# A change to a kernel

A Trainium2 kernel in Tile for eight cores. Each change is traced through the code before it is run; then its result is given, and at the end why.

## The inputs

From the reference program:

~~~python
kernel_name = 'mk_decoder_postln_d1_seqx_r8_e80d7c'
~~~

The reference program's inputs, by name, type and shape, before any split over the cores:

~~~text
x: bfloat16 [8, 256, 128]
ctx_1024: bfloat16 [8, 256, 128]
L0_attn_ln_scale: bfloat16 [128]
L0_attn_ln_bias: bfloat16 [128]
L0_attn_qkv_kernel: bfloat16 [128, 3, 1024]
L0_attn_out_kernel: bfloat16 [1024, 128]
L0_xattn_Wq: bfloat16 [128, 128]
L0_xattn_Wk: bfloat16 [128, 128]
L0_xattn_Wv: bfloat16 [128, 128]
L0_xattn_gru_wih: bfloat16 [384, 128]
L0_xattn_gru_whh: bfloat16 [384, 128]
L0_xattn_gru_bih: bfloat16 [384]
L0_xattn_gru_bhh: bfloat16 [384]
L0_xattn_slot_norm_w: bfloat16 [128]
L0_xattn_input_norm_w: bfloat16 [128]
L0_ffn_w_g: bfloat16 [128, 8]
L0_ffn_c_fc: bfloat16 [8, 128, 512]
L0_ffn_c_proj: bfloat16 [8, 512, 128]
~~~

## The kernel

This version passes the check below.

~~~python
from contextlib import ExitStack
import ml_dtypes
import numpy as np
from concourse import bass, mybir
from concourse.replica_groups import get_cc_xor_peer_info
BF = mybir.dt.bfloat16
F32 = mybir.dt.float32
FR = mybir.dt.float32r
U32 = mybir.dt.uint32
A = mybir.AluOpType
ACT = mybir.ActivationFunctionType
X = mybir.AxisListType.X
SH = ("core_a", "core_b", "hbm")
def input_shard_spec():
    return {"x": (None, SH, None), "ctx_1024": (SH, None, None)}
def _consts():
    q = np.arange(128)
    grp = (q % 32) // 8
    s = q % 8
    k = np.arange(32)
    ml = np.zeros((128, 128), np.float32)
    mr = np.zeros((128, 32), np.float32)
    for b in range(4):
        ml[b] = grp == b
        mr[b] = np.where(k // 8 == b, 0.0, -1e10)
    for a in range(8):
        ml[4 + a] = s == a
        mr[4 + a] = np.where(k % 8 <= a, 0.0, -1e10)
    mr = np.tile(np.repeat(mr, 8, axis=1), (1, 2))
    strict = (q[:, None] < q[None, :]).astype(np.float32)
    incl = (q[:, None] <= q[None, :]).astype(np.float32)
    brow = np.zeros((128, 128), np.float32)
    brow[:2] = 1.0
    e = np.zeros((128, 2), np.float32)
    e[0] = np.float32(ml_dtypes.bfloat16(1e-6))
    e[1] = np.float32(1e-6) - e[0]
    return np.concatenate([ml, mr, strict, incl, brow, e], axis=1).astype(ml_dtypes.bfloat16)
def kernel(tc, ins, outs):
    nc = tc.nc
    out = outs[0]
    V, S, G, T = nc.vector, nc.scalar, nc.gpsimd, nc.tensor
    i = {k.replace("L0_", ""): v for k, v in ins.items()}
    ctab = nc.inline_tensor(_consts(), name="ctab")
    with tc.sbuf_pool(name="w", bufs=1) as wp, ExitStack() as es:
        pools = ExitStack()
        es.enter_context(pools)
        pp = pools.enter_context(tc.psum_pool(name="ps", bufs=4))
        pd = pools.enter_context(tc.psum_pool(name="pd", bufs=2))
        def sb(shape, dt, name):
            return wp.tile(shape, dt, name=name)
        def ps(name, dt=F32):
            return pp.tile([128, 512 if dt == F32 else 1024], dt, name=name, tag="ps")
        def ps2(name):
            return pd.tile([128, 2, 512], F32, name=name, tag="pd")
        sched = tc.manual_schedule(engines={mybir.EngineType.PE, mybir.EngineType.Activation, mybir.EngineType.DVE, mybir.EngineType.Pool})
        sched.__enter__()
        ARS, LNEXP, EXP, GELU = "abs_reciprocal_sqrt_and_small", "natural_log_exp_and_others", "exp_and_others", "gelu_and_others"
        S.preload_act_table_set(ARS)
        epst = sb([128, 3], F32, "epst")
        for n, v in enumerate((1e-6, 1e-5, 64e-5)):
            V.memset(epst[:, n:n + 1], v)
        xs = sb([128, 2, 128], BF, "xs")
        nc.sync.dma_start(out=xs[:], in_=i["x"].rearrange("s (p t) d -> (s p) t d", t=2))
        cb = sb([128, 1026], BF, "cb")
        idn = sb([128, 128], BF, "idn")
        mL, mR = cb[:, 0:128], cb[:, 128:640]
        strict, incl, brow, epsr = cb[:, 640:768], cb[:, 768:896], cb[:, 896:1024], cb[:, 1024:1026]
        lnr = [sb([2, 128], BF, f"lnr{n}") for n in range(2)]
        lnv = sb([128, 4], F32, "lnv")
        def lnload(n, e=G):
            nm = ["attn_ln_scale", "attn_ln_bias", "xattn_slot_norm_w", "xattn_input_norm_w"][n]
            e.dma_start(out=lnr[n // 2][n % 2:n % 2 + 1, :], in_=i[nm].rearrange("(o p) -> o p", o=1))
        lnload(0)
        lnload(1, nc.sync)
        wqkv = sb([128, 3, 1024], BF, "wqkv")
        for n in range(3):
            if n == 2:
                nc.sync.dma_start(out=cb[:], in_=ctab[:, :])
            nc.sync.dma_start(out=wqkv[:, n], in_=i["attn_qkv_kernel"][:, n])
        ctx = sb([128, 2, 128], BF, "ctx")
        nc.sync.dma_start(out=ctx[:], in_=i["ctx_1024"].rearrange("o (p t) d -> (o p) t d", t=2))
        wo = sb([128, 8, 128], BF, "wo")
        nc.sync.dma_start(out=wo[:], in_=i["attn_out_kernel"].rearrange("(t p) d -> p t d", p=128))
        wi = sb([128, 6, 128], BF, "wi")
        nc.sync.dma_start(out=wi[:, 0:3], in_=i["xattn_gru_wih"].rearrange("(t p) d -> p t d", p=128))
        nc.sync.dma_start(out=wi[:, 3:6], in_=i["xattn_gru_whh"].rearrange("(t p) d -> p t d", p=128))
        fc = sb([128, 8, 512], BF, "fc")
        pj = sb([128, 8, 4, 128], BF, "pj")
        def ffn_load(h):
            S.dma_start(out=fc[:, 4 * h:4 * h + 4], in_=i["ffn_c_fc"][4 * h:4 * h + 4].rearrange("e d h -> d e h"))
            S.dma_start(out=pj[:, 4 * h:4 * h + 4].rearrange("p e t d -> p (e t) d"),
                        in_=i["ffn_c_proj"][4 * h:4 * h + 4].rearrange("e (t p) d -> p (e t) d", p=128))
        mhalf = sb([128, 2], F32, "mhalf")
        V.memset(mhalf[:], -0.5)
        V.memset(idn[:], 1.0)
        ones = sb([128, 512], BF, "ones")
        V.memset(ones[:], 1.0)
        brs = sb([1, 384], BF, "brs")
        bh = sb([128, 384], BF, "bh")
        V.memset(bh[:], 0.0)
        stepf = sb([8, 8], BF, "stepf")
        V.memset(stepf[:], 1.0)
        g = sb([128, 8, 2, 128], BF, "g")
        rhs2 = sb([8, 16], BF, "rhs2")
        V.memset(rhs2[:], 0.0)
        vw = sb([128, 2, 386], BF, "vw")
        V.memset(vw[:, :, 0:2], 1.0)
        pid = nc.vector.partition_id()
        G.affine_select(out=idn[:], in_=idn[:], pattern=[[1, 128]], compare_op=A.is_equal, fill=0.0, base=0, channel_multiplier=-1)
        iot = sb([128, 8], F32, "iot")
        G.iota(iot[:], pattern=[[1, 8]], base=0, channel_multiplier=0, allow_small_or_imprecise_dtypes=True)
        G.affine_select(out=stepf[:], in_=stepf[:], pattern=[[1, 8]], compare_op=A.is_gt, fill=0.0, base=0, channel_multiplier=-1)
        w3 = sb([128, 3, 128], BF, "w3")
        wg = sb([128, 8], BF, "wg")
        class LN:
            def __init__(self, src, name, eps, outt, lnexp=False):
                self.__dict__.update(src=src, name=name, eps=eps, outt=outt, lnexp=lnexp)
            def alloc(self):
                self.st = [sb([128, 6], F32, f"{self.name}st{t}") for t in range(2)]
                self.mv = sb([128, 2, 2], F32, f"{self.name}mv")
                self.ve = sb([128, 2], F32, f"{self.name}ve")
                self.r = sb([128, 2], F32, f"{self.name}r")
            def st1(self, t):
                V.bn_stats(out=self.st[t][:], in_=self.src[:, t])
            def ag(self, t):
                V.bn_aggr(out=self.mv[:, t], in_=self.st[t][:])
            def rstd(self):
                var = self.mv[:, :, 1]
                if self.lnexp:
                    S.activation(self.ve[:], var, ACT.Ln, bias=self.eps)
                    S.activation(self.r[:], self.ve[:], ACT.Exp, scale=-0.5)
                else:
                    S.activation(self.r[:], var, ACT.Abs_reciprocal_sqrt, bias=self.eps)
            def stats2(self):
                self.alloc()
                for f in (self.st1, self.ag):
                    for t in range(2):
                        f(t)
                self.rstd()
            def apply(self, t):
                V.tensor_scalar(self.outt[:, t], self.src[:, t], self.mv[:, t, 0:1], self.r[:, t:t + 1], op0=A.subtract, op1=A.mult)
        L = [ps2(f"L{hf}") for hf in range(2)]
        def heat(n, dst, c=512):
            for _ in range(n):
                T.matmul(dst[:, 0:c], lhsT=ones[:, 0:128], rhs=ones[:, 0:c], start=True, stop=True)
        heat(6, ps("warm"))
        xn = sb([128, 2, 128], BF, "xn")
        plv = ps("plv", BF)
        xT = sb([128, 2, 16, 8], BF, "xT")
        ln = LN(xs, "l0", epst[:, 0:1], xn)
        ln.stats2()
        S.preload_act_table_set(LNEXP)
        T.transpose(plv[:, 0:2], lnr[0][:], idn[0:2, 0:2])
        pv_ = []
        for t in range(2):
            ln.apply(t)
            p = ps(f"pxT{t}", BF)
            T.transpose(p[:, 0:128], xn[:, t], idn[:])
            pv_.append(p[:, 0:128].rearrange("p (s j) -> p j s", s=8))
        V.tensor_copy(lnv[:, 0:2], plv[:, 0:2])
        heat(2, L[0][:, 0])
        V.tensor_scalar(xT[:, 0], pv_[0], lnv[:, 0:1], lnv[:, 1:2], op0=A.mult, op1=A.add)
        S.activation(xT[:, 1], pv_[1], ACT.Identity, scale=lnv[:, 0:1], bias=lnv[:, 1:2])
        idr = sb([128, 128], FR, "idr")
        V.tensor_copy(idr[:], idn[:])
        epsf = sb([128, 2], F32, "epsf")
        V.tensor_copy(epsf[:], epsr)
        lnload(2)
        lnload(3)
        for n, nm in enumerate(["Wq", "Wk", "Wv"]):
            G.dma_start(out=w3[:, n], in_=i["xattn_" + nm][:, :])
        bih, bhh = i["xattn_gru_bih"], i["xattn_gru_bhh"]
        G.dma_start(out=brs[0:1, 0:384], in_=bih.rearrange("(o p) -> o p", o=1))
        G.dma_start(out=bh[0:1, :], in_=bhh.rearrange("(o p) -> o p", o=1))
        G.dma_start(out=wg[:], in_=i["ffn_w_g"][:, :])
        x1 = sb([128, 2, 128], BF, "x1")
        cnt_all = sb([8, 16], BF, "cnt_all")
        cnt = sb([1, 16], BF, "cnt")
        G.memset(g[:], 0.0)
        before = sb([8, 1], BF, "before")
        cc = es.enter_context(tc.collective(replica_groups=[list(range(8))], shared_outs=[x1[:], cnt_all[:], g[:]], sems=3))
        r1, r2, r3 = cc.sems
        xTf = xT[:].rearrange("p t j s -> p (t j s)")
        qT = sb([128, 8, 256], BF, "qT")
        kTa = sb([128, 8, 256], BF, "kTa")
        va = sb([128, 2, 1024], BF, "va")
        E = sb([128, 2, 2, 32, 8], BF, "E")
        En = sb([128, 2, 2, 32, 8], BF, "En")
        PT = sb([128, 2, 2, 8, 32], BF, "PT")
        nm = sb([128, 2, 2, 8], BF, "nm")
        sm = sb([128, 2, 2, 8], F32, "sm")
        rs = sb([128, 2, 2, 8], BF, "rs")
        def proj1(w, n, eng):
            p = ps("pqk")
            for m in range(2):
                T.matmul(p[:, m * 256:m * 256 + 256], lhsT=wqkv[:, w, (2 * n + m) * 128:(2 * n + m) * 128 + 128], rhs=xTf, start=True, stop=True)
            d = (qT, kTa)[w][:, 2 * n:2 * n + 2].rearrange("p a b -> p (a b)")
            if eng == "a":
                S.copy(d, p[:])
            else:
                V.tensor_copy(d, p[:])
        def linit(hf):
            for par in range(2):
                T.matmul(L[hf][:, par, 0:256], lhsT=mL, rhs=mR[:, 0:256], start=True, stop=False, skip_group_check=True)
        def proj_v(t, n):
            p = ps("pv")
            T.matmul(p[:], lhsT=xTf[:, t * 128:t * 128 + 128], rhs=wqkv[:, 2, n * 512:n * 512 + 512], start=True, stop=True)
            S.copy(va[:, t, n * 512:n * 512 + 512], p[:])
        def logits(hf):
            for h4 in range(4):
                for t in range(2):
                    for gq in range(4):
                        for par in range(2):
                            c = t * 128 + gq * 32
                            o = L[hf][32 * gq:32 * gq + 32, par, 0:256].rearrange("p (k u) -> p u k", u=8)
                            T.matmul(o[:, t * 4 + h4], lhsT=qT[64 * par:64 * par + 64, hf * 4 + h4, c:c + 32],
                                     rhs=kTa[64 * par:64 * par + 64, hf * 4 + h4, c:c + 32], start=False, stop=False,
                                     skip_group_check=True, tile_position=(64 * par, 32 * gq))
        def mx(hf):
            Lh = L[hf][:, :, 0:256]
            V.tensor_reduce(out=nm[:, hf], in_=Lh.rearrange("p a (k u) -> p a u k", u=8), axis=X, op=A.max, negate=True)
        def sub(hf):
            Lh = L[hf][:, :, 0:256]
            for par in range(2):
                T.matmul(Lh[:, par].rearrange("p (k u) -> p k u", u=8), lhsT=idn[:],
                         rhs=nm[:, hf, par].unsqueeze(1).to_broadcast([128, 32, 8]), start=False, stop=True, skip_group_check=True)
        def ex(hf):
            S.activation(E[:, hf].rearrange("p a k u -> p a (k u)"), L[hf][:, :, 0:256], ACT.Exp, scale=0.125)
        def nsum(hf):
            V.tensor_reduce(out=sm[:, hf], in_=E[:, hf].rearrange("p a k u -> p a u k"), axis=X, op=A.add)
        def norm(hf):
            with nc.allow_low_precision(reason="softmax weights are rounded to bf16"):
                V.reciprocal(rs[:, hf], sm[:, hf])
            for par in range(2):
                V.tensor_tensor(En[:, hf, par], E[:, hf, par], rs[:, hf, par].unsqueeze(1).to_broadcast([128, 32, 8]), op=A.mult)
            V.transpose(PT[:, hf].rearrange("p a u q -> p (a u) q"), En[:, hf].rearrange("p a k u -> p a u k"))
        cms = sb([128, 2], F32, "cms")
        cme = sb([128, 2], F32, "cme")
        cjunk = sb([128, 128], BF, "cjunk")
        ctn = sb([128, 2, 128], BF, "ctn")
        cr = sb([128, 2], F32, "cr")
        proj1(0, 0, "a")
        proj1(1, 0, "v")
        proj1(0, 1, "v")
        proj1(1, 1, "a")
        linit(0)
        proj1(0, 2, "a")
        for t in range(2):
            S.activation(cjunk[:], ctx[:, t], ACT.Square, scale=128 ** -0.5, accum_out=cms[:, t:t + 1])
        G.tensor_scalar(cme[:], cms[:], 1e-6, None, op0=A.add)
        G.tensor_tensor(cr[:], cme[:], mhalf[:], op=A.pow)
        for t in range(2):
            G.tensor_scalar(ctn[:, t], ctx[:, t], cr[:, t:t + 1], None, op0=A.mult)
        logits(0)
        mx(0)
        proj1(1, 2, "v")
        proj1(0, 3, "a")
        proj1(1, 3, "v")
        sub(0)
        ex(0)
        linit(1)
        proj_v(0, 0)
        ffn_load(0)
        logits(1)
        nsum(0)
        mx(1)
        proj_v(0, 1)
        proj_v(1, 0)
        sub(1)
        norm(0)
        ex(1)
        proj_v(1, 1)
        ffn_load(1)
        nsum(1)
        norm(1)
        pre = pd.tile([128, 2, 1024], BF, name="pre", tag="pd")
        for n in range(6):
            T.transpose(pre[:, 0, n * 128:n * 128 + 128], wi[:, n], idn[:])
        for t in range(2):
            T.transpose(pre[:, 1, t * 128:t * 128 + 128], ctn[:, t], idn[:])
        T.transpose(pre[:, 1, 256:258], lnr[1][:], idn[0:2, 0:2])
        wT = sb([128, 768], BF, "wT")
        S.copy(wT[:], pre[:, 0, 0:768])
        C = [ps(f"C{gq}") for gq in range(4)]
        cT = sb([128, 2, 2, 4, 8, 16], BF, "cT")
        def av(hf):
            for t in range(2):
                for h4 in range(4):
                    for par in range(2):
                        for gq in range(4):
                            o = ((hf * 2 + t) * 4 + h4) * 32
                            h = 2 * (hf * 4 + h4) + par
                            T.matmul(C[gq][64 * par:64 * par + 64, o:o + 32], lhsT=va[32 * gq:32 * gq + 32, t, h * 64:h * 64 + 64],
                                     rhs=PT[32 * gq:32 * gq + 32, hf, par, t * 4 + h4], start=True, stop=True,
                                     skip_group_check=True, tile_position=(32 * gq, 64 * par))
            for gq in range(4):
                d = cT[:, hf, :, :, :, 4 * gq:4 * gq + 4].rearrange("p t h s j -> p (t h) j s")
                sr = C[gq][:, hf * 256:hf * 256 + 256].rearrange("p (h j s) -> p h j s", h=8, j=4)
                if gq % 2 and hf == 1:
                    V.tensor_copy(d, sr)
                else:
                    S.copy(d, sr)
        av(0)
        pA = pd.tile([128, 2, 512], F32, name="pA", tag="pd")
        heat(1, pA[:, 1])
        T.matmul(pA[:, 0, 0:128], lhsT=w3[:, 1], rhs=w3[:, 0], start=True, stop=True)
        T.matmul(pA[:, 0, 128:512], lhsT=w3[:, 2], rhs=wT[:, 0:384], start=True, stop=True)
        heat(3, pA[:, 1])
        av(1)
        heat(1, pA[:, 1])
        AB = sb([128, 512], BF, "AB")
        S.copy(AB[:], pA[:, 0])
        V.tensor_copy(lnv[:, 2:4], pre[:, 1, 256:258])
        V.tensor_scalar(lnv[:, 2:3], lnv[:, 2:3], float(128 ** -0.5), None, op0=A.mult)
        pnT = sb([128, 256], BF, "pnT")
        S.activation(pnT[:], pre[:, 1, 0:256], ACT.Copy, scale=lnv[:, 3:4])
        y1 = sb([128, 2, 128], F32, "y1")
        x1s = sb([128, 2, 128], BF, "x1s")
        ln = LN(y1, "l1", epst[:, 1:2], x1s, lnexp=True)
        for t in range(2):
            p = ps("po")
            for hf in range(2):
                for h4 in range(4):
                    T.matmul(p[:, 0:128], lhsT=cT[:, hf, t, h4].rearrange("p s j -> p (s j)"), rhs=wo[:, hf * 4 + h4], start=hf + h4 == 0, stop=hf + h4 == 4)
            V.tensor_tensor(y1[:, t], p[:, 0:128], xs[:, t], op=A.add)
        ln.alloc()
        for f in (ln.st1, ln.ag):
            for t in range(2):
                f(t)
        pK = pd.tile([128, 2, 512], F32, name="pK", tag="pd")
        T.matmul(pK[:, 0, 0:256], lhsT=AB[:, 0:128], rhs=pnT[:], start=True, stop=True)
        kT = sb([128, 256], BF, "kT")
        S.activation(kT[:], pK[:, 0, 0:256], ACT.Copy, scale=lnv[:, 2:3])
        ln.rstd()
        S.preload_act_table_set(EXP)
        pvw = pd.tile([128, 2, 512], F32, name="pvw", tag="pd")
        for t in range(2):
            T.matmul(pvw[:, t, 0:384], lhsT=ones[0:1, 0:128], rhs=brs[0:1, 0:384], start=True, stop=False)
            T.matmul(pvw[:, t, 0:384], lhsT=pnT[:, t * 128:t * 128 + 128], rhs=AB[:, 128:512], start=False, stop=True)
        T.matmul(pK[:, 1, 0:384], lhsT=ones[0:1, 0:128], rhs=brs[0:1, 0:384], start=True, stop=True)
        heat(5, ps("hx"))
        ln.apply(0)
        ln.apply(1)
        n1 = cc.remote_dma_broadcast_einops(x1[:].rearrange("p t d -> p (t d)"), x1s[:].rearrange("p t d -> p (t d)"),
                                            remote_sem=r1, rearrange="R (S p) f -> S (R p) f")
        for t in range(2):
            S.copy(vw[:, t, 2:258], pvw[:, t, 0:256])
            S.activation(vw[:, t, 258:386], pvw[:, t, 256:384], ACT.Copy, scale=2.0)
        epsb = sb([128, 386], BF, "epsb")
        V.tensor_copy(epsb[:, 0:2], epsr)
        V.tensor_scalar(epsb[:, 2:258], pK[:, 1, 0:256], epsf[:, 0:1], None, op0=A.mult)
        V.tensor_scalar(epsb[:, 258:386], pK[:, 1, 256:384], epsf[:, 0:1], 2.0, op0=A.mult, op1=A.mult)
        V.tensor_copy(before[:], stepf[:, bass.ds(pid, 1)])
        pools.close()
        pp = pools.enter_context(tc.psum_pool(name="pt", bufs=7))
        wb = pools.enter_context(tc.psum_pool(name="pw", bufs=1))
        warm = wb.tile([128, 512], F32, name="warm2", tag="pw")
        cc.wait_inc(r1, n1, acquire=[x1[:]])
        h = [x1[:, t] for t in range(2)]
        junk = sb([128, 128], BF, "junk")
        y2 = sb([128, 2, 128], F32, "y2")
        x2 = sb([128, 2, 128], BF, "x2")
        ln = LN(y2, "l2", epst[:, 2:3], x2)
        ln.alloc()
        bhs = [bh] + [sb([128, 384], BF, f"bhs{k}") for k in range(2)]
        ms, r, ph = {}, {}, {}
        def rms(it, t):
            if t == 0:
                ms[it] = sb([128, 2], F32, f"ms{it}")
                r[it] = sb([128, 2], FR, f"r{it}")
            V.tensor_tensor_reduce(junk[:], h[t], h[t], 1.0 / 128, 1e-6 * 4 ** it, A.mult, A.add, ms[it][:, t:t + 1])
            G.tensor_tensor(r[it][:, t:t + 1], ms[it][:, t:t + 1], mhalf[:, 0:1], op=A.pow)
        def tr(it, t):
            if t == 0:
                ph[it] = [ps(f"phT{k}", BF) for k in range(2)]
            T.transpose(ph[it][t][:, 0:128], h[t], idn[:])
        for t in range(2):
            rms(0, t)
            tr(0, t)
        x18 = sb([128, 2, 128], F32, "x18")
        for k in range(2):
            G.tensor_tensor(bhs[k + 1][:], bhs[k][:], bhs[k][:], op=A.add)
        for it in range(3):
            n_ = f"i{it}"
            hT = sb([128, 256], BF, n_ + "hT")
            psc = [ps(f"psc{mt}") for mt in range(2)]
            for t in range(2):
                S.copy(hT[:, t * 128:t * 128 + 128], ph[it][t][:, 0:128])
                for mt in range(2):
                    T.matmul(psc[mt][:, t * 128:t * 128 + 128], lhsT=kT[:, mt * 128:mt * 128 + 128], rhs=hT[:, t * 128:t * 128 + 128], start=True, stop=True, skip_group_check=True)
                if t == 0:
                    heat(1, warm, 256)
            sc = sb([128, 512], F32, n_ + "sc")
            for mt in range(2):
                S.copy(sc[:, mt * 256:mt * 256 + 256], psc[mt][:, 0:256])
            prb = ps("prb")
            gh = sb([128, 2, 384], F32, n_ + "gh")
            pgh = [ps(f"pgh{t}") for t in range(2)]
            def ghm(t, a):
                if a == 0:
                    T.matmul(pgh[t][:, 0:384], lhsT=brow, rhs=bhs[it][:], start=True, stop=False, skip_group_check=True)
                else:
                    T.matmul(pgh[t][:, 0:384], lhsT=hT[:, t * 128:t * 128 + 128], rhs=wT[:, 384:768], start=False, stop=True, skip_group_check=True)
            ghm(0, 0)
            for t in range(2):
                T.matmul(prb[:, t * 128:t * 128 + 128], lhsT=r[it][:, t:t + 1].to_broadcast([128, 128]), rhs=idr[:], start=True, stop=True)
            ghm(0, 1)
            ghm(1, 0)
            ghm(1, 1)
            Em = sb([128, 2, 256], BF, n_ + "Em")
            zm = sb([128, 2], F32, n_ + "zm")
            rz = sb([128, 2], F32, n_ + "rz")
            Ep = sb([128, 2, 256], BF, n_ + "Ep")
            pg = [ps(f"pg{t}") for t in range(2)]
            for mt in range(2):
                mxt = sb([128, 2], F32, f"{n_}mx{mt}")
                ss = psc[mt][:, 0:256]
                V.tensor_tensor_reduce(ss, sc[:, mt * 256:mt * 256 + 256], prb[:, 0:256], 1.0, -3.0e38, A.mult, A.max, mxt[:, 0:1])
                V.tensor_scalar(mxt[:, 1:2], mxt[:, 0:1], -1.0, None, op0=A.mult)
                S.activation(Em[:, mt], ss, ACT.Exp, bias=mxt[:, 1:2], accum_out=zm[:, mt:mt + 1])
            for t in range(2):
                S.activation(gh[:, t], pgh[t][:, 0:384], ACT.Copy, scale=0.5 ** it)
            for mt in range(2):
                V.reciprocal(rz[:, mt:mt + 1], zm[:, mt:mt + 1])
                V.tensor_scalar(Ep[:, mt], Em[:, mt], rz[:, mt:mt + 1], None, op0=A.mult)
            for t in range(2):
                T.matmul(pg[t][:, 2:386], lhsT=brow, rhs=epsb[:, 2:386], start=True, stop=False, skip_group_check=True)
            heat(1, warm)
            for t in range(2):
                T.matmul(prb[:, 256 + t:257 + t], lhsT=brow, rhs=epsb[:, 0:1], start=t == 0, stop=False, skip_group_check=True)
            for mt in range(2):
                for t in range(2):
                    T.matmul(prb[:, 256 + t:257 + t], lhsT=Ep[:, mt, t * 128:t * 128 + 128], rhs=vw[:, mt, 0:1], start=False, stop=mt == 1, skip_group_check=True)
                for t in range(2):
                    T.matmul(pg[t][:, 2:386], lhsT=Ep[:, mt, t * 128:t * 128 + 128], rhs=vw[:, mt, 2:386], start=False, stop=mt == 1, skip_group_check=True)
            heat(8, warm)
            hn_ = [sb([128, 128], BF, f"{n_}h{t}") for t in range(2)]
            def two(c, dt, nm):
                return [sb([128, c], dt, f"{n_}{nm}{t}") for t in range(2)]
            tz, P, nn, om, nw, tzh = two(256, BF, "tz"), two(128, F32, "P"), two(128, BF, "nn"), two(128, BF, "om"), two(128, BF, "nw"), two(128, BF, "tzh")
            zh = two(128, BF if it < 2 else F32, "zh")
            de2 = sb([128, 2], F32, n_ + "de")
            de = [de2[:, t:t + 1] for t in range(2)]
            k2 = 2.0 ** it
            base = h
            if it == 2:
                S.activation(x18[:], x1[:], ACT.Copy, scale=8.0)
                for t in range(2):
                    G.tensor_tensor(x18[:, t], x18[:, t], h[t], op=A.add)
                base = [x18[:, t] for t in range(2)]
            V.reciprocal(de2[:], prb[:, 256:258])
            for t in range(2):
                V.scalar_tensor_tensor(pg[t][:, 2:258], pg[t][:, 2:258], de[t], gh[:, t, 0:256], op0=A.mult, op1=A.add)
                S.activation(tz[t][:], pg[t][:, 2:258], ACT.Tanh, scale=0.5)
                G.tensor_tensor(tzh[t][:], tz[t][:, 128:256], h[t], op=A.mult)
                G.tensor_tensor(zh[t][:], tzh[t][:], base[t], op=A.add)
            for t in range(2):
                V.scalar_tensor_tensor(P[t][:], tz[t][:, 0:128], 1.0, gh[:, t, 256:384], op0=A.add, op1=A.mult)
                V.tensor_scalar(om[t][:], tz[t][:, 128:256], -k2, k2, op0=A.mult, op1=A.add)
                V.scalar_tensor_tensor(pg[t][:, 258:386], pg[t][:, 258:386], de[t], P[t][:], op0=A.mult, op1=A.add)
                S.activation(nn[t][:], pg[t][:, 258:386], ACT.Tanh, scale=0.5)
            if it < 2:
                h = [hn_[t][:] for t in range(2)]
                V.tensor_tensor(nw[0][:], nn[0][:], om[0][:], op=A.mult)
                V.tensor_tensor(hn_[0][:], nw[0][:], zh[0][:], op=A.add)
                V.tensor_tensor(nw[1][:], nn[1][:], om[1][:], op=A.mult)
                tr(it + 1, 0)
                heat(1, warm, 256)
                rms(it + 1, 0)
                V.tensor_tensor(hn_[1][:], nw[1][:], zh[1][:], op=A.add)
                tr(it + 1, 1)
                rms(it + 1, 1)
            else:
                for t in range(2):
                    V.tensor_tensor(nw[t][:], nn[t][:], om[t][:], op=A.mult)
                    V.tensor_tensor(y2[:, t], nw[t][:], zh[t][:], op=A.add)
                    if t:
                        ln.ag(0)
                    else:
                        ln.st1(0)
                ln.st1(1)
                ln.ag(1)
                S.preload_act_table_set(ARS)
                ln.rstd()
                S.preload_act_table_set(GELU)
                for _ in range(5):
                    T.matmul(warm[:], lhsT=nw[1][:], rhs=ones[:], start=True, stop=True)
        for t in range(2):
            ln.apply(t)
        pools.close()
        pd_ = pools.enter_context(tc.psum_pool(name="pdn", bufs=4))
        pu_ = pools.enter_context(tc.psum_pool(name="pup", bufs=4))
        def psd(name, dt=F32):
            return pd_.tile([128, 512 if dt == F32 else 1024], dt, name=name, tag="pd")
        def psu(name):
            return pu_.tile([128, 512], F32, name=name, tag="pu")
        x2T = sb([128, 256], BF, "x2T")
        for t in range(2):
            p = psd(f"px2{t}", BF)
            T.transpose(p[:, 0:128], x2[:, t], idn[:])
            V.tensor_copy(x2T[:, t * 128:t * 128 + 128], p[:, 0:128])
        pl = psd("plog")
        for t in range(2):
            T.matmul(pl[:, t * 8:t * 8 + 8], lhsT=x2T[:, t * 128:t * 128 + 128], rhs=wg[:], start=True, stop=True)
        hTs = {}
        def up(e):
            hT = hTs[e] = sb([128, 4, 256], BF, f"hT{e}")
            for q in range(2):
                p = psu("pfc")
                for m in range(2):
                    T.matmul(p[:, m * 256:m * 256 + 256], lhsT=fc[:, e, (2 * q + m) * 128:(2 * q + m) * 128 + 128], rhs=x2T[:], start=True, stop=True)
                S.activation(hT[:, 2 * q:2 * q + 2].rearrange("p a b -> p (a b)"), p[:], ACT.Gelu)
        def down(e):
            po = psd("ppj")
            for q2 in range(2):
                for t in range(2):
                    for q in (2 * q2, 2 * q2 + 1):
                        T.matmul(po[:, t * 128:t * 128 + 128], lhsT=hTs[e][:, q, t * 128:t * 128 + 128], rhs=pj[:, e, q],
                                 start=q == 0 and t == 0, stop=q == 3, skip_group_check=True)
            return po
        lg = sb([128, 2, 8], F32, "lg")
        V.tensor_copy(lg[:].rearrange("p t e -> p (t e)"), pl[:, 0:16])
        msk = sb([128, 2, 16], BF, "msk")
        pr = sb([128, 2, 2], F32, "pr")
        top = sb([128, 2, 8], F32, "top")
        ix = sb([128, 2, 8], U32, "ix")
        ixf = sb([128, 2, 2], F32, "ixf")
        df = sb([128, 2, 2], F32, "df")
        for t in range(2):
            V.max(out=top[:, t], in_=lg[:, t])
        for t in range(2):
            V.max_index(out=ix[:, t], in_max=top[:, t], in_values=lg[:, t])
        V.tensor_tensor(df[:, :, 0], top[:, :, 0], top[:, :, 1], op=A.subtract)
        V.tensor_copy(ixf[:], ix[:, :, 0:2])
        for t in range(2):
            for c in range(2):
                V.tensor_scalar(msk[:, t, c * 8:c * 8 + 8], iot[:], ixf[:, t, c:c + 1], None, op0=A.is_equal)
        up(0)
        S.activation(df[:, :, 1], df[:, :, 0], ACT.Tanh, scale=0.5)
        up(1)
        up(2)
        pcn = psd("pcn")
        for t in range(2):
            T.matmul(pcn[0:1, 0:16], lhsT=ones[:, 0:1], rhs=msk[:, t], start=t == 0, stop=t == 1)
        V.tensor_copy(cnt[:], pcn[0:1, 0:16])
        n2 = cc.remote_dma_broadcast_einops(cnt_all[:], cnt[:], remote_sem=r2, repeat="R p f -> S (R p) f")
        V.tensor_scalar(pr[:, :, 0], df[:, :, 1], 0.5, 0.5, op0=A.mult, op1=A.add)
        V.tensor_scalar(pr[:, :, 1], df[:, :, 1], -0.5, 0.5, op0=A.mult, op1=A.add)
        pos = {}
        pos[0] = down(0)
        up(3)
        pos[1] = down(1)
        cc.wait_inc(r2, n2, acquire=[cnt_all[:]])
        V.tensor_copy(rhs2[:, 8:16], cnt_all[:, 0:8])
        wts = sb([128, 2, 8], F32, "wts")
        prk = psd("prk")
        for t in range(2):
            o = prk[:, t * 16:t * 16 + 16]
            T.matmul(o, lhsT=strict if t == 0 else incl, rhs=msk[:, 0], start=True, stop=False, skip_group_check=True)
            T.matmul(o, lhsT=strict, rhs=msk[:, 1], start=False, stop=False, skip_group_check=True)
            T.matmul(o, lhsT=before[:, 0:1].to_broadcast([8, 128]), rhs=cnt_all[:], start=False, stop=False, skip_group_check=True)
            T.matmul(o, lhsT=ones[0:8, 0:128], rhs=rhs2[:], start=False, stop=True, skip_group_check=True)
        up(4)
        keep = sb([128, 2, 16], BF, "keep")
        kw = sb([128, 2, 8], F32, "kw")
        for t in range(2):
            V.scalar_tensor_tensor(keep[:, t], prk[:, t * 16:t * 16 + 16], 640.0, msk[:, t], op0=A.is_lt, op1=A.mult)
        for t in range(2):
            V.tensor_scalar(kw[:, t], keep[:, t, 0:8], pr[:, t, 0:1], None, op0=A.mult)
        for t in range(2):
            V.scalar_tensor_tensor(wts[:, t], keep[:, t, 8:16], pr[:, t, 1:2], kw[:, t], op0=A.mult, op1=A.add)
        acc = [x2]
        y = sb([128, 2, 128], BF, "y")
        na = [sb([128, 2, 128], F32, f"acc{e}") for e in range(8)]
        ln = LN(na[7], "l3", epst[:, 1:2], y)
        for e in range(8):
            if e >= 2:
                if 4 < e + 2 < 8:
                    up(e + 2)
                pos[e] = down(e)
            for t in range(2):
                V.scalar_tensor_tensor(na[e][:, t], pos[e][:, t * 128:t * 128 + 128], wts[:, t, e:e + 1], acc[-1][:, t], op0=A.mult, op1=A.add)
            acc.append(na[e])
        S.preload_act_table_set(ARS)
        ln.stats2()
        for t in range(2):
            ln.apply(t)
        S.copy(g[:, 0], y[:])
        sched.__exit__(None, None, None)
        for arm in tc.SwitchCoreId([mybir.EngineType.Pool], n=128):
            me_ = arm.logical % 8
            if me_ == 0:
                tot = sum(bin(get_cc_xor_peer_info(arm.logical + k, k).peer_dma_mask).count("1") for k in range(1, 8))
                cc.wait_inc(r3, tot, acquire=[g[:]])
            else:
                pi = get_cc_xor_peer_info(arm.logical, me_)
                cc.remote_dma(g[:, me_], y[:], remote_sem=r3, pid=pi.peer_pid, routing_id=pi.peer_routing_id, dma_engine_mask=pi.peer_dma_mask)
        es.close()
        for q, e in enumerate([nc.sync, S]):
            e.dma_start(out=out[q * 4:q * 4 + 4].rearrange("b (p q) d -> p b (q d)", q=2),
                        in_=g[:, q * 4:q * 4 + 4].rearrange("p b t d -> p b (t d)"))
~~~

## The check

Each version is built for the chip and then run in the instruction-level simulator with its race detector on. The run must end, and the outputs must be finite and agree with the reference within bounds. A version can fail by a data race, a semaphore race, a deadlock, NaN or inf, wrong values, a read of memory that it has not written, or a refusal by the build. The simulator fills memory that was never written with NaN and refuses most reads of bytes that still belong to an earlier tile. Tile gives a tile its slot at its first write; tiles of one tag take their slots in the order in which the code first writes them, while other ready work may be reordered; a deadlock over slots is found when the kernel is built.

## Change 1, to the kernel above

~~~diff
--- before.py
+++ after.py
@@ -27,14 +27,14 @@
         ml[4 + a] = s == a
         mr[4 + a] = np.where(k % 8 <= a, 0.0, -1e10)
     mr = np.tile(np.repeat(mr, 8, axis=1), (1, 2))
-    strict = (q[:, None] < q[None, :]).astype(np.float32)
-    incl = (q[:, None] <= q[None, :]).astype(np.float32)
+    key = 2 * (q % 64) + q // 64
+    strict = (key[:, None] < key[None, :]).astype(np.float32)
     brow = np.zeros((128, 128), np.float32)
     brow[:2] = 1.0
     e = np.zeros((128, 2), np.float32)
     e[0] = np.float32(ml_dtypes.bfloat16(1e-6))
     e[1] = np.float32(1e-6) - e[0]
-    return np.concatenate([ml, mr, strict, incl, brow, e], axis=1).astype(ml_dtypes.bfloat16)
+    return np.concatenate([ml, mr, strict, brow, e], axis=1).astype(ml_dtypes.bfloat16)
 def kernel(tc, ins, outs):
     nc = tc.nc
     out = outs[0]
@@ -61,10 +61,10 @@
             V.memset(epst[:, n:n + 1], v)
         xs = sb([128, 2, 128], BF, "xs")
         nc.sync.dma_start(out=xs[:], in_=i["x"].rearrange("s (p t) d -> (s p) t d", t=2))
-        cb = sb([128, 1026], BF, "cb")
+        cb = sb([128, 898], BF, "cb")
         idn = sb([128, 128], BF, "idn")
         mL, mR = cb[:, 0:128], cb[:, 128:640]
-        strict, incl, brow, epsr = cb[:, 640:768], cb[:, 768:896], cb[:, 896:1024], cb[:, 1024:1026]
+        strict, brow, epsr = cb[:, 640:768], cb[:, 768:896], cb[:, 896:898]
         lnr = [sb([2, 128], BF, f"lnr{n}") for n in range(2)]
         lnv = sb([128, 4], F32, "lnv")
         def lnload(n, e=G):
@@ -100,7 +100,8 @@
         V.memset(bh[:], 0.0)
         stepf = sb([8, 8], BF, "stepf")
         V.memset(stepf[:], 1.0)
-        g = sb([128, 8, 2, 128], BF, "g")
+        gA = sb([128, 8, 128], BF, "gA")
+        gB = sb([64, 8, 256], BF, "gB")
         rhs2 = sb([8, 16], BF, "rhs2")
         V.memset(rhs2[:], 0.0)
         vw = sb([128, 2, 386], BF, "vw")
@@ -176,10 +177,9 @@
         x1 = sb([128, 2, 128], BF, "x1")
         cnt_all = sb([8, 16], BF, "cnt_all")
         cnt = sb([1, 16], BF, "cnt")
-        G.memset(g[:], 0.0)
         before = sb([8, 1], BF, "before")
-        cc = es.enter_context(tc.collective(replica_groups=[list(range(8))], shared_outs=[x1[:], cnt_all[:], g[:]], sems=3))
-        r1, r2, r3 = cc.sems
+        cc = es.enter_context(tc.collective(replica_groups=[list(range(8))], shared_outs=[x1[:], cnt_all[:], gA[:], gB[:]], sems=4))
+        r1, r2, r3, r4 = cc.sems
         xTf = xT[:].rearrange("p t j s -> p (t j s)")
         qT = sb([128, 8, 256], BF, "qT")
         kTa = sb([128, 8, 256], BF, "kTa")
@@ -494,32 +494,35 @@
             return pd_.tile([128, 512 if dt == F32 else 1024], dt, name=name, tag="pd")
         def psu(name):
             return pu_.tile([128, 512], F32, name=name, tag="pu")
-        x2T = sb([128, 256], BF, "x2T")
-        for t in range(2):
-            p = psd(f"px2{t}", BF)
+        x2T = sb([128, 2, 2, 64], BF, "x2T")
+        px = []
+        for t in range(2):
+            p = pu_.tile([128, 1024], BF, name=f"px2{t}", tag="pu")
             T.transpose(p[:, 0:128], x2[:, t], idn[:])
-            V.tensor_copy(x2T[:, t * 128:t * 128 + 128], p[:, 0:128])
-        pl = psd("plog")
-        for t in range(2):
-            T.matmul(pl[:, t * 8:t * 8 + 8], lhsT=x2T[:, t * 128:t * 128 + 128], rhs=wg[:], start=True, stop=True)
-        hTs = {}
-        def up(e):
-            hT = hTs[e] = sb([128, 4, 256], BF, f"hT{e}")
-            for q in range(2):
-                p = psu("pfc")
-                for m in range(2):
-                    T.matmul(p[:, m * 256:m * 256 + 256], lhsT=fc[:, e, (2 * q + m) * 128:(2 * q + m) * 128 + 128], rhs=x2T[:], start=True, stop=True)
-                S.activation(hT[:, 2 * q:2 * q + 2].rearrange("p a b -> p (a b)"), p[:], ACT.Gelu)
-        def down(e):
-            po = psd("ppj")
-            for q2 in range(2):
-                for t in range(2):
-                    for q in (2 * q2, 2 * q2 + 1):
-                        T.matmul(po[:, t * 128:t * 128 + 128], lhsT=hTs[e][:, q, t * 128:t * 128 + 128], rhs=pj[:, e, q],
-                                 start=q == 0 and t == 0, stop=q == 3, skip_group_check=True)
-            return po
+            V.tensor_copy(x2T[:, :, t], p[:, 0:128].rearrange("d (h p) -> d h p", h=2))
+        xh = [x2T[:, H].rearrange("d t p -> d (t p)") for H in range(2)]
+        pgt = psd("pgt")
+        for H in range(2):
+            T.matmul(pgt[:, H * 8:H * 8 + 8], lhsT=xh[H], rhs=wg[:], start=True, stop=True)
+        units = [(e, H) for H in range(2) for e in range(8)]
+        hTs, pos = {}, {}
+        def up(k):
+            e, H = units[k]
+            hT = hTs[k] = sb([128, 4, 128], BF, f"hT{k}")
+            p = psu("pfc")
+            for m in range(4):
+                T.matmul(p[:, m * 128:m * 128 + 128], lhsT=fc[:, e, m * 128:m * 128 + 128], rhs=xh[H], start=True, stop=True)
+            S.activation(hT[:].rearrange("p a b -> p (a b)"), p[:], ACT.Gelu)
+        def down(k):
+            e, H = units[k]
+            if k % 2 == 0:
+                pos[k] = psd("ppj")
+            po = pos[k] = pos[k - k % 2]
+            o = po[:, (k % 2) * 128:(k % 2) * 128 + 128]
+            for q in range(4):
+                T.matmul(o, lhsT=hTs[k][:, q], rhs=pj[:, e, q], start=q == 0, stop=q == 3, skip_group_check=True)
         lg = sb([128, 2, 8], F32, "lg")
-        V.tensor_copy(lg[:].rearrange("p t e -> p (t e)"), pl[:, 0:16])
+        V.tensor_copy(lg[:].rearrange("p t e -> p (t e)"), pgt[:, 0:16])
         msk = sb([128, 2, 16], BF, "msk")
         pr = sb([128, 2, 2], F32, "pr")
         top = sb([128, 2, 8], F32, "top")
@@ -536,66 +539,97 @@
             for c in range(2):
                 V.tensor_scalar(msk[:, t, c * 8:c * 8 + 8], iot[:], ixf[:, t, c:c + 1], None, op0=A.is_equal)
         up(0)
+        up(1)
         S.activation(df[:, :, 1], df[:, :, 0], ACT.Tanh, scale=0.5)
-        up(1)
         up(2)
-        pcn = psd("pcn")
-        for t in range(2):
-            T.matmul(pcn[0:1, 0:16], lhsT=ones[:, 0:1], rhs=msk[:, t], start=t == 0, stop=t == 1)
-        V.tensor_copy(cnt[:], pcn[0:1, 0:16])
+        up(3)
+        down(0)
+        for t in range(2):
+            T.matmul(pgt[0:1, 16:32], lhsT=ones[:, 0:1], rhs=msk[:, t], start=t == 0, stop=t == 1)
+        up(4)
+        down(1)
+        V.tensor_copy(cnt[:], pgt[0:1, 16:32])
         n2 = cc.remote_dma_broadcast_einops(cnt_all[:], cnt[:], remote_sem=r2, repeat="R p f -> S (R p) f")
         V.tensor_scalar(pr[:, :, 0], df[:, :, 1], 0.5, 0.5, op0=A.mult, op1=A.add)
         V.tensor_scalar(pr[:, :, 1], df[:, :, 1], -0.5, 0.5, op0=A.mult, op1=A.add)
-        pos = {}
-        pos[0] = down(0)
-        up(3)
-        pos[1] = down(1)
+        up(5)
+        pxm = pu_.tile([128, 1024], BF, name="pxm", tag="pu")
+        for H in range(2):
+            T.transpose(pxm[:, H * 128:H * 128 + 128], xh[H], idn[:])
+        xm = sb([128, 2, 128], BF, "xm")
+        V.tensor_copy(xm[:].rearrange("p t d -> p (t d)"), pxm[:, 0:256])
+        down(2)
+        up(6)
+        down(3)
+        up(7)
+        down(4)
         cc.wait_inc(r2, n2, acquire=[cnt_all[:]])
         V.tensor_copy(rhs2[:, 8:16], cnt_all[:, 0:8])
         wts = sb([128, 2, 8], F32, "wts")
-        prk = psd("prk")
-        for t in range(2):
-            o = prk[:, t * 16:t * 16 + 16]
-            T.matmul(o, lhsT=strict if t == 0 else incl, rhs=msk[:, 0], start=True, stop=False, skip_group_check=True)
-            T.matmul(o, lhsT=strict, rhs=msk[:, 1], start=False, stop=False, skip_group_check=True)
+        for H in range(2):
+            o = pgt[:, 32 + H * 16:48 + H * 16]
+            if H == 1:
+                T.matmul(o, lhsT=ones[:, 0:128], rhs=msk[:, 0], start=True, stop=False, skip_group_check=True)
+            T.matmul(o, lhsT=strict, rhs=msk[:, H], start=H == 0, stop=False, skip_group_check=True)
             T.matmul(o, lhsT=before[:, 0:1].to_broadcast([8, 128]), rhs=cnt_all[:], start=False, stop=False, skip_group_check=True)
             T.matmul(o, lhsT=ones[0:8, 0:128], rhs=rhs2[:], start=False, stop=True, skip_group_check=True)
-        up(4)
+        up(8)
+        down(5)
         keep = sb([128, 2, 16], BF, "keep")
         kw = sb([128, 2, 8], F32, "kw")
         for t in range(2):
-            V.scalar_tensor_tensor(keep[:, t], prk[:, t * 16:t * 16 + 16], 640.0, msk[:, t], op0=A.is_lt, op1=A.mult)
+            V.scalar_tensor_tensor(keep[:, t], pgt[:, 32 + t * 16:48 + t * 16], 640.0, msk[:, t], op0=A.is_lt, op1=A.mult)
         for t in range(2):
             V.tensor_scalar(kw[:, t], keep[:, t, 0:8], pr[:, t, 0:1], None, op0=A.mult)
         for t in range(2):
             V.scalar_tensor_tensor(wts[:, t], keep[:, t, 8:16], pr[:, t, 1:2], kw[:, t], op0=A.mult, op1=A.add)
-        acc = [x2]
         y = sb([128, 2, 128], BF, "y")
         na = [sb([128, 2, 128], F32, f"acc{e}") for e in range(8)]
+        def add(k):
+            e, H = units[k]
+            V.scalar_tensor_tensor(na[e][:, H], pos[k][:, (k % 2) * 128:(k % 2) * 128 + 128], wts[:, H, e:e + 1],
+                                   (na[e - 1] if e else xm)[:, H], op0=A.mult, op1=A.add)
         ln = LN(na[7], "l3", epst[:, 1:2], y)
-        for e in range(8):
-            if e >= 2:
-                if 4 < e + 2 < 8:
-                    up(e + 2)
-                pos[e] = down(e)
-            for t in range(2):
-                V.scalar_tensor_tensor(na[e][:, t], pos[e][:, t * 128:t * 128 + 128], wts[:, t, e:e + 1], acc[-1][:, t], op0=A.mult, op1=A.add)
-            acc.append(na[e])
-        S.preload_act_table_set(ARS)
-        ln.stats2()
-        for t in range(2):
-            ln.apply(t)
-        S.copy(g[:, 0], y[:])
+        ln.alloc()
+        after = {6: [], 7: [0, 1], 9: [2, 8, 3], 11: [9, 4, 10, 5], 13: [11, 6, 12, 7]}
+        for k in range(6, 16):
+            if k + 3 < 16:
+                up(k + 3)
+            if k == 15:
+                S.preload_act_table_set(ARS)
+            down(k)
+            for j in after.get(k, []):
+                add(j)
+            if k == 13:
+                ln.st1(0)
+                ln.ag(0)
+                V.tensor_scalar_add(ln.ve[:, 0:1], ln.mv[:, 0, 1:2], 1e-5)
+                G.tensor_tensor(ln.r[:, 0:1], ln.ve[:, 0:1], mhalf[:, 0:1], op=A.pow)
+        add(13)
+        ln.apply(0)
+        n4 = cc.remote_dma_broadcast_einops(gA[:], y[:, 0], remote_sem=r4, repeat="R p f -> S p R f")
+        add(14)
+        add(15)
+        ln.st1(1)
+        ln.ag(1)
+        S.activation(ln.r[:, 1:2], ln.mv[:, 1, 1:2], ACT.Abs_reciprocal_sqrt, bias=ln.eps)
+        ln.apply(1)
+        cc.wait_inc(r4, n4, acquire=[gA[:]])
+        for t in range(2):
+            nc.sync.dma_start(out=out[:, 0:128].rearrange("b (p t) d -> t p b d", t=2)[t], in_=gA[t * 64:t * 64 + 64])
         sched.__exit__(None, None, None)
         for arm in tc.SwitchCoreId([mybir.EngineType.Pool], n=128):
             me_ = arm.logical % 8
             if me_ == 0:
-                tot = sum(bin(get_cc_xor_peer_info(arm.logical + k, k).peer_dma_mask).count("1") for k in range(1, 8))
-                cc.wait_inc(r3, tot, acquire=[g[:]])
+                tot = 2 * sum(bin(get_cc_xor_peer_info(arm.logical + k, k).peer_dma_mask).count("1") for k in range(1, 8))
+                cc.wait_inc(r3, tot, acquire=[gB[:]])
             else:
                 pi = get_cc_xor_peer_info(arm.logical, me_)
-                cc.remote_dma(g[:, me_], y[:], remote_sem=r3, pid=pi.peer_pid, routing_id=pi.peer_routing_id, dma_engine_mask=pi.peer_dma_mask)
+                for t in range(2):
+                    cc.remote_dma(gB[:, me_, t * 128:t * 128 + 128], y[t * 64:t * 64 + 64, 1], remote_sem=r3, pid=pi.peer_pid,
+                                  routing_id=pi.peer_routing_id, dma_engine_mask=pi.peer_dma_mask)
         es.close()
-        for q, e in enumerate([nc.sync, S]):
-            e.dma_start(out=out[q * 4:q * 4 + 4].rearrange("b (p q) d -> p b (q d)", q=2),
-                        in_=g[:, q * 4:q * 4 + 4].rearrange("p b t d -> p b (t d)"))
+        outB = out[:, 128:256].rearrange("b (p t) d -> p b t d", t=2)
+        for t in range(2):
+            S.dma_start(out=outB[:, 0, t], in_=y[t * 64:t * 64 + 64, 1])
+        nc.sync.dma_start(out=outB[:, 1:8].rearrange("p b t d -> p b (t d)"), in_=gB[:, 1:8])
~~~

### Trace

1. Inventory, in diff order.
 - `_consts`: `incl` goes, `strict` uses `key = 2 * (q % 64) + q // 64`; the table becomes 128+512-128+... columns, checked in step 2.
 - `cb` is now 898 wide with new slices.
 - `g` is replaced by `gA` [128,8,128] and `gB` [64,8,256].
 - `G.memset(g[:], 0.0)` is removed; `shared_outs` names `gA`, `gB`; there are four semaphores, with `r4` new.
 - `x2T` is split in halves H; `px*` move to tag "pu"; `pgt` (tag "pd") replaces `plog`, `pcn` and `prk`.
 - `up`/`down` work on 16 units; two units share one "ppj" bank.
 - New `pxm`/`xm`, `add(k)` and the `after` table.
 - The half-0 tail goes out by broadcast on `r4`, with output from `gA`; half 1 goes to core 0 through `gB` on `r3`, two DMAs per peer.
 - The final stores read `y` and `gB[:, 1:8]`.

2. Do the table widths agree? `ml` 128, `mr` tiled to 32·8·2 = 512, `strict` 128, `brow` 128, `e` 2: 898 in all. `strict` = 640:768, `brow` = 768:896, `epsr` = 896:898. No use of `incl` is left in the printed code. The widths agree.

3. Is the token order right? The old row at partition P and index t is token 2P+t. `x2T[:, :, t]` takes `"d (h p) -> d h p"`, so P = 64H+p. `xh[H]` flattens (t p), so partition t·64+p holds token 128H+2p+t. The key of q = t·64+p is 2p+t, the order within the half. For H=1, `lhsT=ones[:, 0:128], rhs=msk[:, 0]` adds all of half 0. The rank is therefore strict over the 256 tokens, followed by the same `before` and `rhs2` terms. The numbers match the old count.

4. Are accumulation bits lost in `pgt`? The PSUM page says that a first matmul clears bits over the whole bank in the written quadrants, but leaves data. Columns 0:8 and 8:16 are single matmuls. Columns 16:32 run t=0 then t=1, adjacent on PE. Ranks for H=0 run strict(start), before, ones(stop); H=1 then starts. No open group meets another's start. In `ppj`, unit k runs its four q before unit k+1 starts, so down(1) clears bits of a finished group and keeps its data. Nothing is lost.

5. Can "pd" slots deadlock? There are four: `pgt`, ppj0, ppj2, ppj4 (in down(0), down(2), down(4)). down(6) needs `pgt` free; its last readers are the `keep` lines, issued before the loop on DVE. Those wait for `rhs2`, hence `r2`, whose count was sent after down(1).
 - ppj8 at k=8 needs add(0) and add(1): `7: [0, 1]`, issued at k=7.
 - ppj10 needs add(2), add(3): `9: [2, 8, 3]`.
 - ppj12 needs 8 and 9: `9: [2, 8, 3]` and `11: [9, 4, 10, 5]`.
 - ppj14 needs 4 and 5: `11: [9, 4, 10, 5]`.
 Each release precedes its request.

6. Do the adds read what exists? Half 0 runs 0, 1, 2, 3, 4, 5, 6, 7 in order; half 1 runs 8 in k=9, 9 and 10 in k=11, 11 and 12 in k=13, then 13, 14, 15. add(12) reads `pos[12]` after down(12) and down(13). `na[7][:, 0]` is complete at add(7), before `ln.st1(0)`. `xm` is written before the first add. One PSUM input per VectorE operation, as the PSUM page demands.

7. No cycle appears.

8. The pow path: `V.tensor_scalar_add` takes SBUF [128,1] fp32, and GpSimd reads `ve` and `mhalf`, both SBUF. `ln.alloc()` supplies the tiles. `y[:, 0]` is written before its broadcast, and `apply(1)` writes the disjoint `y[:, 1]`.

9. Semaphores: `r4` carries only the broadcast with `n4`. On `r3` each of seven peers now sends two DMAs, and `tot` has the factor 2. The wait is for the full sum, so no part of the count can satisfy it early. Pool waits on `r4` on every core only after its own broadcast, so no core holds another up by that wait.

10. Shapes of the stores: `out[:, 0:128]` as t, p=64, b, d against `gA[t*64:t*64+64]` [64,8,128] agrees. `outB[:, 0, t]` [64,128] against `y[t*64:t*64+64, 1]` agrees, and `outB[:, 1:8]` [64,7,256] against `gB[:, 1:8]` agrees. The byte ranges in `out` do not overlap. Partition 64 feeding partition 0 is a DMA move, with dim 0 stepping partitions on each side.

11. Who writes `gB[:, 1:8]` before that last store? The only writers printed are `cc.remote_dma(gB[:, me_, ...], ...)` with `pid=pi.peer_pid`. On core me_ the XOR peer is logical me_ ^ me_ = 0, so all seven senders write into core 0. Core 0 gets slots 1 to 7 with both 128-column parts, and its slot 0 is never read. That core is whole.

12. On cores 1 to 7, `gB` receives nothing. The arm for `me_ != 0` only sends from `y`. The line `nc.sync.dma_start(out=outB[:, 1:8]..., in_=gB[:, 1:8])` stands outside `SwitchCoreId`, so it runs on those cores too. Before the change, `G.memset(g[:], 0.0)` gave those slots zeros on each core; the diff drops it and puts nothing in its place. `x1`, `cnt_all` and `gA` need no such fill, because every core receives every rank in them. Listing `gB[:]` in `shared_outs` names the tile but no printed line fills it. So on seven cores the store reads 64 partitions × 7 × 256 elements that were never written, which the simulator holds as NaN.

13. Could that be harmless? The old code left zeros and only own data on cores 1 to 7, so values there cannot have been compared with the reference. That says nothing about a read of unwritten bytes, nor about finiteness, which the check names separately. Whether `cc.collective` fills its shared tiles is not printed.

14. Weighing: slots, accumulation, order and counts close. The one fault standing is the store of unwritten `gB` on cores 1 to 7, met on every schedule at the end of the kernel. A read of never-written memory is the expected failure, with NaN in those cores' outputs as its other face; a pass remains possible if only core 0 is examined.

Verdict before the run: it reads memory that it has not written, or goes out of bounds (chance of passing: 42 in 100).

### Result

The version read memory that it had not written, or went out of bounds.

~~~text
concourse.bass_interp.WorkerFailure: Worker process crashed during simulation: 2 (exit code 1), 3 (exit code 1), 4 (exit code 1), 5 (exit code 1), 7 (exit code 1), 8 (exit code 1)
Worker 2 raised RuntimeError: Attempt to read data for sbuf tensor gB_144 (id: 25) accessed memory that's uninitialized
(The other workers' errors are in this exception's `raised`, and on stderr.)
~~~

## Trying a fix

Step 12 found this fault. The message's `gB_144` is the tile `gB` that the final `outB[:, 1:8]` store reads; it names workers 2, 3, 4, 5, 7 and 8. A local fill before `tc.collective` must replace the dropped `G.memset(g[:], 0.0)`, ahead of any peer's send.

~~~diff
--- before.py
+++ after.py
@@ -178,4 +178,5 @@
         cnt_all = sb([8, 16], BF, "cnt_all")
         cnt = sb([1, 16], BF, "cnt")
+        G.memset(gB[:], 0.0)
         before = sb([8, 1], BF, "before")
         cc = es.enter_context(tc.collective(replica_groups=[list(range(8))], shared_outs=[x1[:], cnt_all[:], gA[:], gB[:]], sems=4))
~~~

The memset writes all 64 partitions and eight slots of `gB` on every core, so the last store finds written bytes everywhere. It stands where the old fill of `g` stood, before the collective opens, so the peers' writes into core 0 should follow it. It adds no tile and changes no count. The remaining risk is a fault that the crash hid: a race on `r3` or `r4`, or wrong values from the new token order. Chance of passing: 82 in 100.

The patched version passed the check.

The pass confirms that a local fill of `gB` ahead of the collective ends the unwritten read; the patched version was not run on a chip. It cures the fault, since each core's last store again has defined bytes, as in the first kernel. It keeps the split gather and all its counts, and gives up only the removal of the memset: cores 1 to 7 again store zeros as placeholders in the slots that no peer fills. Slot 0 of `gB` is never read, so filling it is more than the store needs; a fill of slots 1 to 7 was not tried.

## Why change 1 failed

The deciding rule, from the stated check, is that a `dma_start`'s read of SBUF bytes never written is refused, whatever core makes it and whether or not the value matters. Before the change `G.memset(g[:], 0.0)` protected the final stores on every core. On a chip (not run) the seven other cores would likely store leftover SBUF bytes where passing versions store placeholder zeros, and core 0's result would be untouched.

The trace in hindsight. Step 12 decided it, and step 11's account of core 0 holds.

Step 9 is false in "Pool waits on `r4` on every core": here `cc.wait_inc` on `r4`, one of `cc.sems`, without `block_collective=True` executes nothing and holds no engine. Later accesses to `gA` wait, here the two stores that read it.

The result settles step 13's doubt: the collective does not fill its shared tiles. Since the patched version adds only the memset, the check raised no objection to the slots, ranks and order that the other steps traced.

To carry over. When a gather to one core gets a new receive buffer and the old buffer's memset is deleted, check on each non-receiving core who writes the bytes that a store outside the per-core arms will read.
